# A change to a kernel

A Trainium2 kernel in Tile. Each change is traced through the code before it is run; then its result is given, and at the end why.

## The inputs

From the reference program:

~~~python
kernel_name = 'mk_pixart_seq_d1_seqx_r4_5fe24f'
~~~

The reference program's inputs, by name, type and shape:

~~~text
x: float32 [16, 256, 256]
cond_1024: float32 [16, 256]
ctx_1024: float32 [16, 256, 256]
L0_xcond_W_mod: float32 [256, 1536]
L0_xcond_b_mod: float32 [1536]
L0_xcond_W_qkv: float32 [256, 768]
L0_xcond_b_qkv: float32 [768]
L0_xcond_W_proj: float32 [256, 256]
L0_xcond_b_proj: float32 [256]
L0_xcond_W_qc: float32 [256, 256]
L0_xcond_b_qc: float32 [256]
L0_xcond_W_kvc: float32 [256, 512]
L0_xcond_b_kvc: float32 [512]
L0_xcond_W_cproj: float32 [256, 256]
L0_xcond_b_cproj: float32 [256]
L0_xcond_W_mlp1: float32 [256, 1024]
L0_xcond_b_mlp1: float32 [1024]
L0_xcond_W_mlp2: float32 [1024, 256]
L0_xcond_b_mlp2: float32 [256]
~~~

## The kernel

This version passes the check below. Parts that the changes do not touch are left out, as marked.

~~~python
from collections import defaultdict
from itertools import chain
from contextlib import ExitStack
import concourse.bass as bass
import concourse.tile as tile
from concourse import mybir
from concourse.masks import make_identity
from concourse._compat import with_exitstack
F32 = mybir.dt.float32
F32R = mybir.dt.float32r
AF = mybir.ActivationFunctionType
ALU = mybir.AluOpType
AX = mybir.AxisListType
P = 128
EPS = 1e-6
@with_exitstack
def pixart_block(
    ctx: ExitStack,
    tc: tile.TileContext,
    x, cond, ctxt,
    W_mod, b_mod, W_qkv, W_proj, b_proj, W_qc, W_kvc,
    W_cproj, b_cproj, W_mlp1, W_mlp2, b_mlp2, bias_rows,
    out,
):
    nc = tc.nc
    B, N, H = x.shape
    NH = 16
    HD = H // NH
    SCALE = HD ** -0.5
    NT = N // P
    KC = H // P
    MLP = W_mlp1.shape[1]
    NF = MLP // P
    class InOrder:
        def __init__(self, eng, on):
            self.eng, self.on = eng, on
        def __getattr__(self, op):
            f = getattr(self.eng, op)
            def issue(*a, **k):
                i = f(*a, **k)
                return tc.keep_in_program_order(i) if self.on else i
            return issue
    E_ = {'CUT': 8, 'LN': {'s': 'pool', 'c': 'pool', 'q': 'pool'}, 'ON': (1, 1, 1), 'L0': -16, 'L1': 1, 'S0': -7, 'A0': 0, 'T0': 1, 'S1': 5, 'A1': 7, 'L2': 9, 'T1': 9, 'S2': 32, 'AP': 23, 'DV': (0, 1), 'HP': (1, 0), 'BZ': {}, 'AV': {1: [(1, 2), (1, 3)], 9: [(0, 0), (0, 1)]}, 'AHEAD': (0, 0, 0, 0, 0, 2), 'TW': {(21, 6): 'cb', (23, 5): 'u0', (23, 7): 'u1', (25, 2): 'u2', (27, 3): 'u3', (27, 7): 'h2a', (28, 0): 'l2 h0p u5', (28, 2): 'h1p', (28, 4): 'h3p', (28, 7): 'u4 u6', (29, 0): 'l3d', (29, 1): 'l0', (29, 2): 'l1', (29, 7): 'h5p', (30, 1): 'u7 h6d h7p', (30, 3): 'h4p', (31, 1): 'l4 l6d', (31, 2): 'l5d x2', (31, 4): 'l7', (31, 7): 'b2'}, 'BE': 'G0 av P g0 A1 G1 G2 N1 F7 g1 S0 PF s2 G3 aT aL p2 a2 G4 x3 b3 S1 S2 T2 C r0 G5 S3 G6 S4 s3 CF x4 F8 g2 G7 S5 F9 p3 S6 G8 a3 r1 G9 F10 G10 T3 g3 b4 S7 s4 F11 S8 S9 F12 G11 p4 a4 F13 r2 S10 G12 x5', 'XP': 1, 'IL': 1, 'MF': 0, 'SH': 4, 'RAMP': 1, 'HA': 1, 'MP': 16, 'W': (7, 1, 0, 0), 'PRE': 'load z0kp silu b12 turn brow L0a z0qp L0b b4 L0d T0t hik scale lok sc1 lg L1a b5 T0h L1b T0l ld2 one0 shift b3 K0a bk hiq lc L1d lp L2a K0m loq K0h T1t K0y0p T1h K0l K0x0 bq hiv K0l0 T1l z1qp K0x1 K0l1 Q0a Q0m K1a K0y1p lov Q0h Q0l Q0x1 K1b Q0l0 bv z1kp V0a Q0l1 Q0x0 Q1a Q1b L2b Q1y0 K1x0 V0b K1l b9 Q0y0p Q0y1p Q1l', 'SL': {(-1, 0): 'L2c ld3 K1l0 K1y1', (-1, 1): 'Q1l0 T2t Q1y1 V1a T2h Q1x0 K1l1 K1x1 T2p', (-1, 2): 'wm V1b Q1x1 z2kp vone', (-1, 3): 'ga K1y0', (-1, 4): 'pb M0 Q1l1 ld4 gs L3a', (-1, 5): 'L3b L3p one1', (-1, 6): 'one2 K2a L3c K2m', (-1, 7): 'z2qp mods cb', (0, 0): 'gm lx sp0', (0, 2): 'sp1 sc2', (0, 3): 'sp3', (0, 6): 'sp2', (1, 4): 'sp4'}}
    PE = InOrder(nc.tensor, True)
    ACT, DVE, POOL, SP = (InOrder(e, True) for e in (nc.scalar, nc.vector, nc.gpsimd, nc.sync))
    const = ctx.enter_context(tc.tile_pool(name="const", bufs=1))
    work = ctx.enter_context(tc.tile_pool(name="work", bufs=2))
    dram = ctx.enter_context(tc.tile_pool(name="dram", bufs=2, space=bass.MemoryType.DRAM))
    psum = ctx.enter_context(tc.tile_pool(name="psum", bufs=2, space=bass.MemoryType.PSUM))
    LONG, SHORT = "gen", "tr"
    ps_turn = [0]
    def ps_gen(name, tag=None):
        if tag is None and ps_turn[0] is not None:
            ps_turn[0] ^= 1
            tag = (SHORT, LONG)[ps_turn[0]]
        tag = tag or SHORT
        return psum.tile([P, 512], F32, tag=tag, name=name, bufs=2)
    wz = const.tile([P, P], F32, name="wz")
    DVE.memset(wz, 0.0)
    ident = const.tile([P, P], F32, name="ident")
    make_identity(nc, ident)
    mhalf = const.tile([P, 2], F32, name="mhalf")
    POOL.memset(mhalf, -0.5)
    big = [const.tile([P, 2, 8, N], F32R, name=f"big{i}") for i in range(3)]
    vts = [const.tile([P, NT, NH, 32], F32, name=f"v{i}") for i in range(3)]
    mxs = [const.tile([P, 160], F32, name=f"mx{i}") for i in range(3)]
    for t_ in mxs:
        POOL.memset(t_, 0.0)
    wself = const.tile([P, 16, H], F32R, name="wself")
    ones = const.tile([8, N], F32, name="ones")
    DVE.memset(ones, 1.0)
    BMOD, BQKV, BQC, BKVC, BM1 = 0, 12, 18, 20, 24
    ct_ = work.tile([B, 2, H], F32, tag="qkh", name="c_sb", bufs=3)
    c_sb, th = ct_[:, 0], ct_[:, 1]
    SP.dma_start(c_sb, cond)
    X = {}
    def tok(ap, b):
        return ap[b].rearrange("(t p) h -> p t h", p=P)
    def load_x(b):
        X[b] = work.tile([P, NT, H], F32, tag="x", name=f"x_{b}", bufs=5)
        SP.dma_start(X[b], tok(x, b))
    brow = const.tile([32, P], F32, name="brow")
    def stage(w_ap, c0, name, tag="pt", bufs=5, t=None, q=SP):
        if t is None:
            t = work.tile([P, KC, H], F32, tag=tag, name=name, bufs=bufs)
        q.dma_start(t, w_ap[:, c0:c0 + H].rearrange("(k p) c -> p k c", p=P))
        return t
    def split(hi, lo, src, eng=POOL, hp=0):
        (DVE, POOL, ACT)[E_['HP'][hp]].tensor_copy(hi, src) if E_['HP'][hp] < 2 else ACT.copy(hi, src)
        eng.tensor_tensor(lo, src, hi, ALU.subtract)
    def wtile(name, c):
        return [const.tile([P, KC, c], F32R, name=f"{name}{s}") for s in ("h", "l")]
# ... lines 93 to 95 left out
    cpT = const.tile([P, 12, B], F32, name="cpT")
    bqkv = const.tile([P, 6, B], F32, name="bqkv")
    sc1 = const.tile([P, 2, 2, B], F32, name="sc1")
    bT = const.tile([P, 32], F32, name="bT")
    sT = const.tile([P, KC, B], F32, name="sT")
    cb = const.tile([P, H], F32, name="cb")
    gd = dram.tile([B, 4, H], F32, name="gd", bufs=1)
    cd = dram.tile([1, H], F32, name="cd", bufs=1)
    st = psum.tile([P, 2, 512], F32, tag="st", name="st", bufs=1)
    sp = [psum.tile([P, 512], F32, tag=f"s{r}", name=f"s{r}", bufs=1) for r in range(2)]
# ... lines 106 to 119 left out
    def busy(n, where):
        for _ in range(n):
            PE.matmul(where[:, :P], wz, wz, start=True, stop=True)
    ts = [work.tile([P, 2, KC, H], F32, tag="pt", name=f"wf{i}", bufs=5) for i in range(3)]
    wm0, wm1, wk, wq, wv = (ts[i // 2][:, i % 2] for i in range(5))
    dummy = const.tile([P, 2], F32, name="dummy")
    def f_load():
        X[0] = work.tile([P, NT, H], F32, tag="x", name="x_0", bufs=5)
        ACT.dma_start(X[0], tok(x, 0))
        stage(W_mod, H, "", t=wm1)
        SP.dma_start(brow, bias_rows)
        stage(W_qkv, H, "", t=wk)
        stage(W_mod, 0, "", t=wm0)
        stage(W_qkv, 0, "", t=wq)
        load_x(1)
        stage(W_qkv, 2 * H, "", t=wv)
    def f_silu():
        ACT.activation(dummy, mhalf, AF.Tanh)
        ACT.activation(th, c_sb, AF.Tanh, scale=0.5)
        DVE.scalar_tensor_tensor(th, th, 1.0, c_sb, ALU.add, ALU.mult)
    def f_turn():
        pst = st[:, 1, 480:]
        for k in range(KC):
            PE.transpose(pst[:, k * B:(k + 1) * B], th[:, k * P:(k + 1) * P], ident[:B, :B])
        ACT.mul(sT.rearrange("p k b -> p (k b)"), pst[:, :KC * B], 0.5)
    def f_brow():
        pst = sp[1][:, :32]
        PE.transpose(pst[:, :32], brow, ident[:32, :32])
        ACT.copy(bT, pst[:, :32])
    def f_scale():
        cols(cpT[:, 2:4], [wm1], sT, bT[:, BMOD + 2:BMOD + 4], "scale")
    def f_sc1():
        DVE.tensor_scalar(sc1[:, 0], cpT[:, 2:4], 1.0, None, ALU.add)
    def f_shift():
        cols(cpT[:, 0:2], [wm0], sT, bT[:, BMOD:BMOD + 2], "shift")
    def f_b(i):
        w = (wq, wk, wv)[i]
        cols(bqkv[:, 2 * i:2 * i + 2], [w], cpT, bT[:, BQKV + 2 * i:BQKV + 2 * i + 2], "b" + "qkv"[i])
    def f_hi(i):
        ACT.copy((Wq, Wk, Wv)[i][0], (wq, wk, wv)[i])
    def f_lo(i):
        w = (Wq, Wk, Wv)[i]
        (POOL if i < 2 else DVE).tensor_tensor(w[1], (wq, wk, wv)[i], w[0], ALU.subtract)
    gA = []
    def f_loads_g():
        gb = work.tile([B, 2, 2, H], F32, tag="pt", name="gb", bufs=5)
        gA.extend([gb[:, 0], gb[:, 1], stage(W_mod, 2 * H, "wga", "g", 3)])
        SP.dma_start(gA[1][:, 0], b_mod[2 * H:3 * H].partition_broadcast(B))
    def f_loads_p():
        gA.append(stage(W_proj, 0, "wp_f", "g", 3))
        SP.dma_start(gA[1][:, 1], b_proj.partition_broadcast(B))
    cB = []
    def f_loads_c():
        cB.extend([const.tile([1, H], F32, name="bc"), stage(W_cproj, 0, "wcp_f", "x1", 7)])
        SP.dma_start(cB[0], b_cproj.partition_broadcast(1))
    def f_ga():
        pst = ps_gen("ps_ga")
        for k in range(KC):
            PE.matmul(pst[:B, :H], sT[:, k], gA[2][:, k], start=(k == 0), stop=(k == KC - 1))
        DVE.tensor_tensor(gA[0][:, 0], pst[:B, :H], gA[1][:, 0], ALU.add)
    def f_pb():
        pst = ps_gen("ps_pb")
        for k in range(KC):
            PE.matmul(pst[:B, :H], bqkv[:, 4 + k], gA[3][:, k], start=(k == 0), stop=(k == KC - 1))
        DVE.tensor_tensor(gA[0][:, 1], pst[:B, :H], gA[1][:, 1], ALU.add)
    def f_gs():
        POOL.tensor_tensor(gA[0][:, 1], gA[0][:, 1], gA[0][:, 0], ALU.mult)
        SP.dma_start(gd[:, 0:2], gA[0])
    def f_cb():
        pst = ps_gen("ps_cb")
        for k in range(KC):
            PE.matmul(pst[:1, :H], bT[:, BKVC + 2 + k:BKVC + 3 + k], cB[1][:, k],
                      start=(k == 0), stop=(k == KC - 1))
        DVE.tensor_tensor(cB[0], pst[:1, :H], cB[0], ALU.add)
        SP.dma_start(cd, cB[0])
    def f_loads_x():
        cB.extend([stage(W_kvc, 0, "wkc_f", "g", 3), stage(W_qc, 0, "wqc_f", "c", 2),
                   stage(W_kvc, H, "wvc_f", "x1", 7)])
    def f_split(i):
        w = (Wp, Wkc, Wqc, Wvc, Wcp)[i]
        split(w[0], w[1], (gA, cB, cB, cB, cB)[i][(3, 2, 3, 4, 1)[i]])
    wm = []
    def f_wm():
        wm.extend(stage(W_mod, c * H, f"wmod{c}", "x1", 7) for c in (3, 4))
        gm.append(stage(W_mod, 5 * H, "wmod5", "x1", 7))
        gm.append(work.tile([B, 2, H], F32, tag="x1", name="gB", bufs=7))
        SP.dma_start(gm[1][:, 0], b_mod[5 * H:6 * H].partition_broadcast(B))
        SP.dma_start(gm[1][:, 1], b_mlp2.partition_broadcast(B))
    gm = []
    def f_gm():
        w, gB = gm
        pst = ps_gen("ps_gm")
        for k in range(KC):
            PE.matmul(pst[:B, :H], sT[:, k], w[:, k], start=(k == 0), stop=(k == KC - 1))
        DVE.tensor_tensor(gB[:, 0], pst[:B, :H], gB[:, 0], ALU.add)
        POOL.tensor_tensor(gB[:, 1], gB[:, 1], gB[:, 0], ALU.mult)
        SP.dma_start(gd[:, 2:4], gB)
    def f_mods():
        cols(cpT[:, 6:10], wm, sT, bT[:, BMOD + 6:BMOD + 10], "mods", ps_gen("ps_mods"))
    def f_sc2():
        DVE.tensor_scalar(sc1[:, 1], cpT[:, 8:10], 1.0, None, ALU.add)
    class Box:
        pass
    def layernorm(src, name):
        o = Box()
        def stats():
            o.st = work.tile([P, NT, 6], F32, tag="bnst", name=f"st_{name}")
            for t in range(NT):
                DVE.bn_stats(o.st[:, t], src()[:, t])
        def rstd(power=True):
            o.mv = work.tile([P, NT, 2], F32, tag="bnmv", name=f"mv_{name}")
            for t in range(NT):
                DVE.bn_aggr(o.mv[:, t], o.st[:, t])
            o.rs = work.tile([P, NT], F32, tag="rstd", name=f"rs_{name}")
            if power:
                o.pow()
        def pow():
            POOL.tensor_scalar(o.rs, o.mv[:, :, 1], EPS, None, ALU.add)
            POOL.tensor_tensor(o.rs, o.rs, mhalf, ALU.pow)
        def apply(eng=E_['LN'].get(name[0])):
            o.xn = work.tile([P, NT, H], F32, tag="xn", name=f"xn_{name}", bufs=3)
            for t in range(NT):
                if eng == "act":
                    ACT.activation(o.xn[:, t], src()[:, t], AF.Identity, bias=o.nb[:, t:t + 1],
                                   scale=o.rs[:, t:t + 1])
                else:
                    (DVE if eng == "dve" else POOL).tensor_scalar(
                        o.xn[:, t], src()[:, t], o.mv[:, t, 0:1], o.rs[:, t:t + 1],
                        ALU.subtract, ALU.mult)
        def shift():
            o.nb = work.tile([P, NT], F32, tag="nb", name=f"nb_{name}")
            POOL.tensor_scalar(o.nb, o.mv[:, :, 0], -1.0, None, ALU.mult)
            POOL.tensor_tensor(o.nb, o.nb, o.rs, ALU.mult)
        o.steps, o.pow, o.shift = [stats, rstd, apply], pow, shift
        return o
    def whole(pieces, o):
        for i, p in enumerate(pieces):
            PE.transpose(o.ps[:, i * P:(i + 1) * P], p, ident)
    HALF = 0.53
    def after(name):
        gate = PE.nop()
        tc.add_manual_dep(gate.ins, name, mybir.DependencyInfo(
            mybir.DependencyClass.Sync, mybir.DependencyReason.DATA), reason="one bank, two halves of the array")
    def half_turns(pieces, o):
        done = []
        def half(h):
            rows = slice(64 * h, 64 * h + 64)
            for i, p in enumerate(pieces):
                if i == 0 and done:
                    after(done[0])
                ins = PE.transpose(o.ps[:, i * P + 64 * h:i * P + 64 * h + 64], p[rows], ident[rows, rows])
                if i == len(pieces) - 1:
                    done.append(ins.ins.name)
                yield HALF
        return half(0), half(1)
    def transposed(src, name, scale=None, pool=False, bias=None):
        o = Box()
        def pieces():
            o.ps = ps_gen(f"psT_{name}", SHORT)
            return [src()[:, t, f * P:(f + 1) * P] for f in range(KC) for t in range(NT)]
        def turn():
            whole(pieces(), o)
        def halves():
            return half_turns(pieces(), o)
        def evac():
            y = o.y = work.tile([P, KC, N], F32, tag="y", name=f"y_{name}", bufs=2)
            if scale is None:
                ACT.copy(y.rearrange("p k n -> p (k n)"), o.ps)
            else:
                for f in range(KC):
                    ACT.activation(y[:, f], o.ps[:, f * N:(f + 1) * N], AF.Identity, scale=scale[f],
                                   bias=bias[f] if bias else 0.0)
        def cut():
            hi = work.tile([P, KC, N], F32R, tag="xTh", name=f"xTh_{name}", bufs=5)
            lo = work.tile([P, KC, N], F32R, tag="xTl", name=f"xTl_{name}", bufs=5)
            o.xT = (hi, lo)
            POOL.tensor_copy(hi, o.y)
            POOL.tensor_tensor(lo, o.y, hi, ALU.subtract)
        def high():
            hi = work.tile([P, KC, N], F32R, tag="xTh", name=f"xTh_{name}", bufs=5)
            lo = work.tile([P, KC, N], F32R, tag="xTl", name=f"xTl_{name}", bufs=5)
            o.xT = (hi, lo)
            if scale is None:
                ACT.copy(hi.rearrange("p k n -> p (k n)"), o.ps)
            else:
                for f in range(KC):
                    ACT.activation(hi[:, f], o.ps[:, f * N:(f + 1) * N], AF.Identity, scale=scale[f])
        def low():
            hi, lo = o.xT
            if scale is None:
                DVE.tensor_tensor(lo.rearrange("p k n -> p (k n)"), o.ps,
                                  hi.rearrange("p k n -> p (k n)"), ALU.subtract)
            else:
                for f in range(KC):
                    DVE.scalar_tensor_tensor(lo[:, f], o.ps[:, f * N:(f + 1) * N], scale[f],
                                             hi[:, f], ALU.mult, ALU.subtract)
        def low_pool():
            hi, lo = o.xT
            y = work.tile([P, KC, N], F32, tag="y", name=f"y_{name}", bufs=2)
            if scale is None:
                ACT.copy(y.rearrange("p k n -> p (k n)"), o.ps)
            else:
                for f in range(KC):
                    ACT.activation(y[:, f], o.ps[:, f * N:(f + 1) * N], AF.Identity, scale=scale[f])
            POOL.tensor_tensor(lo, y, hi, ALU.subtract)
        o.parts = [turn, high, low]
        o.low_pool, o.low_dve = low_pool, low
        o.turn, o.high, o.low = turn, high, low_pool if pool else low
        o.halves, o.evac, o.cut = halves, evac, cut
        return o
    def mm3(dst, W, f, xT):
        n = 0
        for k in range(KC):
            for a, b in ((W[0], xT[0]), (W[0], xT[1]), (W[1], xT[0])):
                PE.matmul(dst, a[:, k, f * P:(f + 1) * P], b[:, k],
                          start=(n == 0), stop=(n == 3 * KC - 1))
                n += 1
    def mm3_tok(dst, xT, t, W, kn=KC, start=True, stop=True):
        n = 0
        for k in range(kn):
            for a, b in ((xT[0], W[0]), (xT[0], W[1]), (xT[1], W[0])):
                PE.matmul(dst, a[:, k, t * P:(t + 1) * P], b[:, k],
                          start=(start and n == 0), stop=(stop and n == 3 * kn - 1))
                n += 1
    def lane(o, half):
        rows = slice(half * 64, half * 64 + 64)
# ... lines 346 to 363 left out
    def lane0(x):
        if x:
            x.ps, x.fresh = ps_gen(f"ps_{x.name}", LONG), True
        return lane(x, 0) if x else iter(())
    def lane1(y):
        return lane(y, 1) if y else iter(())
    def take(it, n):
        for _ in range(n):
            yield next(it, 1)
    def beside(a, b):
        ab, at = [chain(*a), chain(*b)], [0, 0]
        while min(at) < 1e9:
            i = at[1] < at[0]
            at[i] += next(ab[i], 1e9)
    def to_stack(W, src, bias, dst, which, name):
# ... lines 379 to 381 left out
        def first():
            o.ps = ps_gen(f"ps_{name}", LONG)
            mm3(o.ps[:, 0:N], W, 0, src.xT)
        def third():
            mm3(o.ps[:, N:], W, 1, src.xT)
        def second():
            third()
            high()
        def high():
            o.hi = work.tile([P, KC, N], F32R, tag="qkh", name=f"h_{name}", bufs=3)
            for f in range(KC):
                ACT.activation(o.hi[:, f], o.ps[:, f * N:(f + 1) * N], AF.Identity, bias=bias[f])
        def low():
            o.lo = work.tile([P, KC, N], F32R, tag="qkl", name=f"l_{name}", bufs=3)
            for f in range(KC):
                DVE.scalar_tensor_tensor(o.lo[:, f], o.ps[:, f * N:(f + 1) * N], bias[f], o.hi[:, f],
                                         ALU.add, ALU.subtract)
        def low_pool():
            o.lo = work.tile([P, KC, N], F32R, tag="qkl", name=f"l_{name}", bufs=3)
            y = work.tile([P, KC, N], F32, tag="A", name=f"y_{name}", bufs=1)
            for f in range(KC):
                ACT.activation(y[:, f], o.ps[:, f * N:(f + 1) * N], AF.Identity, bias=bias[f])
            POOL.tensor_tensor(o.lo, y, o.hi, ALU.subtract)
        def send(f, part, q=SP):
            row = f * 64 + ((0, 3 - lo_row)[part] if part < 2 else lo_row)
            q.dma_start(dst[row:row + 4 * HD - 3:4].bitcast(F32), (o.hi if part < 2 else o.lo)[:, f].bitcast(F32))
        def send_all():
            for part in range(3):
                for f in range(KC):
                    send(f, part)
# ... lines 412 to 414 left out
        o.low_pool = low_pool
        o.high, o.low = high, low
        o.send_high = lambda: [send(f, part) for part in range(2) for f in range(KC)]
        o.send_low = lambda: [send(f, 2) for f in range(KC)]
        o.steps = [first, second, lambda: (low(), send_all())]
        return o
    def to_v(W, src, vt, name):
        o = Box()
        o.W, o.src, o.tok, o.name = W, src, True, f"v_{name}"
        def first():
            o.ps = ps_gen(f"psv_{name}", SHORT)
            mm3_tok(o.ps[:, 0:H], src.xT, 0, W)
        def second():
            mm3_tok(o.ps[:, H:], src.xT, 1, W)
            keep()
        def keep():
            ACT.copy(vt[:, :, :, 0:HD], o.ps.rearrange("p (t h i) -> p t h i", t=NT, h=NH))
        o.steps = [first, second]
        o.keep = keep
        return o
    X1 = {}
    G = {}
    X2d = dram.tile([B, N, H], F32, name="x2d", bufs=1)
    def load(u):
        if u.kind == "s":
            load_x(u.b)
        elif u.kind == "m":
            mlp_load(u.b)
        else:
            u.ct = work.tile([P, NT, H], F32, tag="c", name=f"c_{u.b}")
            SP.dma_start(u.ct, tok(ctxt, u.b))
    def bc_t(ap):
        return ap.unsqueeze(1).to_broadcast([P, NT, H])
    def build_pre(u):
        b = u.b
        u.mx = mxs[u.n % 3]
        if u.kind == "s":
            ln = layernorm(lambda: X[b], f"s{b}")
            u.ln = [ln]
            T = transposed(lambda: ln.xn, f"s{b}", [sc1[:, 0, f, b:b + 1] for f in range(KC)])
# ... lines 455 to 458 left out
        else:
            lc = layernorm(lambda: u.ct, f"c{b}")
            lx = layernorm(lambda: X1[b], f"q{b}")
            u.ln = [lc, lx]
            Tc = transposed(lambda: lc.xn, f"c{b}", pool=True)
            Tx = transposed(lambda: lx.xn, f"q{b}", pool=True)
            u.T = [Tc, Tx]
            u.K = to_stack(Wkc, Tc, [bT[:, BKVC + f:BKVC + f + 1] for f in range(KC)], u.k, 1, f"kc{b}")
            u.Q = to_stack(Wqc, Tx, [bT[:, BQC + f:BQC + f + 1] for f in range(KC)], u.q, 0, f"qc{b}")
            u.V = to_v(Wvc, Tc, u.v, f"c{b}")
    def build_post(u):
        b, name = u.b, f"{u.kind}{u.b}"
        W = Wp if u.kind == "s" else Wcp
        o = Box()
        def begin():
            if u.kind == "c":
                return
            G[b] = work.tile([P, 2, H], F32, tag="g", name=f"g_{b}", bufs=3)
            SP.dma_start(G[b].rearrange("p a h -> p (a h)"),
                         gd[b, 0:2].rearrange("a h -> (a h)").partition_broadcast(P))
        def gate():
            if u.kind == "c":
                return
            o.xg = work.tile([P, NT, H], F32, tag="x1", name=f"xg_{b}", bufs=7)
            POOL.tensor_tensor(o.xg, X[b], bc_t(G[b][:, 1]), ALU.add)
        def pieces(hf):
            o.ps = ps_gen(f"psA{hf}_{name}", SHORT)
            return [u.oT[hf][:, r, t * P:(t + 1) * P] for t in range(NT) for r in range(2)]
        def turn(hf):
            whole(pieces(hf), o)
        def halves(hf):
            return half_turns(pieces(hf), o)
        def norm(hf):
            if hf == 0:
                o.A = work.tile([P, NT, H], F32, tag="A", name=f"A_{name}", bufs=1)
            pv = o.ps.rearrange("p (x h c) -> p x h c", x=4, h=4)
            rc = work.tile([P, 4, 4, 1], F32, tag="rc", name=f"rc{hf}_{name}")
            DVE.reciprocal(rc, pv[:, :, :, HD:HD + 1])
            A = o.A.rearrange("p t (r f) -> p (t r) f", r=2)[:, :, 64 * hf:64 * hf + 64]
            DVE.tensor_tensor(A.rearrange("p x (h i) -> p x h i", h=4),
                              pv[:, :, :, 0:HD], rc.to_broadcast([P, 4, 4, HD]), ALU.mult)
        aT = transposed(lambda: o.A, f"a{name}", pool=True)
        def proj(half):
            if half == 0:
                o.ps = ps_gen(f"psP_{name}")
            for t in range(NT):
                for k in range(KC):
                    for a, b in (((1, 0),) if half else ((0, 0), (0, 1))):
                        PE.matmul(o.ps[:, t * H:(t + 1) * H], aT.xT[a][:, k, t * P:(t + 1) * P], W[b][:, k],
                                  start=(half == t == k == b == 0), stop=(half == 1 and t == NT - 1 and k == KC - 1),
                                  skip_group_check=True)
        def end():
            t1 = work.tile([P, NT, H], F32, tag="t1", name=f"t1_{name}")
            o.t1 = t1
            ACT.copy(t1.rearrange("p t h -> p (t h)"), o.ps)
        def add():
            t1 = o.t1
            if u.kind == "s":
                POOL.tensor_tensor(t1, t1, bc_t(G[b][:, 0]), ALU.mult)
                X1[b] = o.xg
                POOL.tensor_tensor(X1[b], o.xg, t1, ALU.add)
            else:
                POOL.tensor_tensor(t1, t1, X1[b], ALU.add)
                o.out = t1
        def store():
            if u.kind == "c":
                SP.dma_start(tok(X2d, b), o.out)
        def finish():
            o.out = work.tile([P, NT, H], F32, tag="t1", name=f"t1_{name}")
            DVE.tensor_tensor(o.out.rearrange("p t h -> p (t h)"), o.ps,
                              X1[b].rearrange("p t h -> p (t h)"), ALU.add)
            store()
        o.finish = finish
        o.W, o.src, o.tok, o.name = W, aT, True, f"P_{name}"
        o.aT, o.begin, o.gate, o.turn, o.norm, o.proj, o.end, o.add, o.store = aT, begin, gate, turn, norm, proj, end, add, store
        u.post, o.halves, o.n = o, halves, u.n
    def heads(g):
        return [(par, 2 * g + j) for j in range(2) for par in range(2)]
    turn_of_s = [0]
    def side(home, r):
        return home[r] if isinstance(home, (list, tuple)) else home[:, r]
    def s_tile(u, g, par, t, bank=None, home=sp):
# ... lines 541 to 545 left out
        for j in range(2):
            PE.matmul(side(home, bank)[:, j * N:(j + 1) * N],
                      u.q[par * 64:par * 64 + 63, 2 * g + j, t * P:(t + 1) * P],
                      u.k[par * 64:par * 64 + 63, 2 * g + j, :], start=True, stop=True)
            if j == 0:
                yield 1
        mx = u.mx[:, 128 * (g // 2):128 * (g // 2) + 16].rearrange("p (r a t) -> p r a t", r=2, a=4)
        a = slice(2 * (g % 2), 2 * (g % 2) + 2)
        if alone or apart:
            DVE.tensor_reduce(mx[:, par, a, t], side(home, bank).rearrange("p (j n) -> p j n", j=2),
# ... lines 556 to 559 left out
        yield 1
    def m_part(u, hf):
        u.pm = ps_gen(f"psm_{u.n}_{hf}", SHORT)
        PE.transpose(u.pm[:, :P], u.mx[:, 32 * hf:32 * hf + P], ident)
        m_send(u, hf)
    def m_halves(u, hf):
        o = Box()
        o.ps = u.pm = ps_gen(f"psm_{u.n}_{hf}", SHORT)
        return half_turns([u.mx[:, 32 * hf:32 * hf + P]], o)
    def m_send(u, hf):
        m = work.tile([P, P], F32R, tag="m", name=f"m_{u.n}_{hf}", bufs=1)
        at = 96 * hf
        ACT.mul(m[at:at + 16], u.pm[at:at + 16, :P], -1.0)
        SP.dma_start(u.q[63:128:64, 4 * hf:4 * hf + 4, :].bitcast(F32), m[at:at + 16].bitcast(F32))
    def t_part(u, pair, par, st):
        for c in range(NT):
            PE.matmul(side(st, par)[:, c * N:(c + 1) * N],
                      u.k[par * 64:par * 64 + 64, pair, c * P:(c + 1) * P],
                      u.q[par * 64:par * 64 + 64, pair, :], start=True, stop=True)
            if c == 0:
                yield 1
        yield 1
    def exp(u, pair, st):
        u.pt[pair] = work.tile([P, 2, NT, N], F32, tag="pt", name=f"pt_{u.n}_{pair}", bufs=5)
        if isinstance(st, list):
            for r in range(2):
                ACT.activation(u.pt[pair][:, r].rearrange("p c n -> p (c n)"), st[r], AF.Exp, scale=SCALE)
            return
        ACT.activation(u.pt[pair].rearrange("p r c n -> p (r c n)"), st.rearrange("p r n -> p (r n)"),
                       AF.Exp, scale=SCALE)
    later = []
    def exps():
        for f in later:
            f()
        later.clear()
    def in_turn(*pieces):
        for _ in range(2):
            for f in pieces:
                next(f)
    def av_part(u, g):
        if g % 2 == 0:
            u.po = ps_gen(f"o_{u.n}_{g}", SHORT).rearrange("p (g n) -> p g n", g=2)
        for c in range(NT):
            for h in range(4):
                par, pair = g % 2, g // 2 * 4 + h
                PE.matmul(u.po[h * 32:(h + 1) * 32, g % 2], u.v[:, c, par * 8 + pair], u.pt[pair][:, par, c],
                          start=(c == 0), stop=(c == NT - 1), tile_position=(0, h * 32))
        if g % 2 == 1:
            oT = work.tile([P, 2, N], F32, tag="oT", name=f"oT_{u.n}_{g}")
            last = u.n == nu - 1 and g == 3
            (DVE.tensor_copy if last else ACT.copy)(oT.rearrange("p g n -> p (g n)"),
                                                    u.po.rearrange("p g n -> p (g n)"))
            u.oT.append(oT)
# ... lines 613 to 623 left out
        u.oT, u.pt = [], {}
        units.append(u)
    nu = len(units)
    M = {}
    def mlp_load(b):
        m = M[b] = M.get(b) or Box()
        if not hasattr(m, "h"):
            m.h, m.hT, m.kept = {}, {}, []
        m.xt = work.tile([P, NT, H], F32, tag="x" if b > 1 else "c", name=f"x2_{b}", bufs=5 if b > 1 else 2)
        SP.dma_start(m.xt, tok(X2d, b))
        m.ln = layernorm(lambda: m.xt, f"m{b}")
    def mlp_bias(b):
        POOL.tensor_tensor(M[b].xt, M[b].xt, bc_t(cb), ALU.add)
    def mlp_stats(b, power=False):
        M[b].ln.steps[0]()
        M[b].ln.steps[1](power)
    def mlp_apply(b):
        M[b].ln.steps[2]("dve")
    def mlp_gates(b):
        m = M[b]
        m.g = work.tile([P, 2, H], F32, tag="g", name=f"gm_{b}", bufs=3)
        SP.dma_start(m.g.rearrange("p a h -> p (a h)"),
                     gd[b, 2:4].rearrange("a h -> (a h)").partition_broadcast(P))
    def mlp_residual(b):
        m = M[b]
        m.xg = work.tile([P, NT, H], F32, tag="x1", name=f"xmg_{b}", bufs=7)
        DVE.tensor_tensor(m.xg, m.xt, bc_t(m.g[:, 1]), ALU.add)
    def mlp_T(b):
# ... lines 652 to 657 left out
        y = work.tile([P, KC, N], F32, tag="y", name=f"xTf_m{b}", bufs=2)
# ... lines 659 to 670 left out
    TURN = 6
    def mlp_turn(b):
        m = M[b]
        m.z = work.tile([P, 4, KC, NT * 32], F32, tag="xn", name=f"z_{b}", bufs=3)
        m.y = work.tile([P, 4, KC, NT * 32], F32, tag="y", name=f"yT_{b}", bufs=2)
        for t in range(NT):
            DVE.transpose(m.z[:, :, :, 32 * t:32 * t + 32].rearrange("p j k c -> p k j c"),
                          m.ln.xn[:, t].rearrange("p (k c j) -> p k j c", k=KC, j=4))
        for a in range(4):
            SP.dma_start(m.y[:, a].rearrange("p k c -> p (k c)"),
                         m.z[32 * a:32 * a + 32].rearrange("r j k c -> r j (k c)"))
    def mlp_turned(b):
        m = M[b]
        hi, lo = m.xT = (Wkc, Wqc)[b % 2]
        for f in range(KC):
            DVE.tensor_scalar(m.z[:, :, f], m.y[:, :, f], sc1[:, 1, f, b:b + 1],
                              cpT[:, 6 + f, b:b + 1], ALU.mult, ALU.add)
        y = m.z.rearrange("p a k c -> p k a c")
        hi, lo = [w.rearrange("p k (a c) -> p k a c", a=4) for w in (hi, lo)]
        DVE.tensor_copy(hi, y)
        DVE.tensor_tensor(lo, y, hi, ALU.subtract)
    NCH = NF // 2
    def mlp_first(b, c):
        ph = ps_gen(f"ph_{b}_{c}", LONG).rearrange("p (j n) -> p j n", j=2)
        for j in range(2):
            mm3(ph[:, j], W1, 2 * c + j, M[b].xT)
        M[b].h[c] = ph
# ... lines 698 to 700 left out
        def keep():
            kept = park() if callable(park) else park
            for j in range(2):
                f = BM1 + 2 * c + j
                ACT.activation(kept[:, j], o.ps[:, j * N:(j + 1) * N], AF.Identity, bias=bT[:, f:f + 1])
            M[b].h[c] = kept
            M[b].kept.append(c)
        o.high = o.keep = keep
        o.low = o.send_high = o.send_low = lambda: None
        return o
    def ahead_of_mlp(n, b):
        u = Box()
        u.n, u.kind, u.b = n, "m", b
        m = M[b] = M.get(b) or Box()
        if not hasattr(m, "h"):
            m.h, m.hT, m.kept = {}, {}, []
        return u
    def mlp_gelu(b, c):
# ... lines 719 to 722 left out
        hf, hh, hl = [work.tile([P, 2, N], t, tag=tag, name=f"{n}_{b}_{c}", bufs=bufs)
# ... lines 724 to 737 left out
    def mlp_second(b, c):
# ... lines 739 to 743 left out
        if done:
            t1 = work.tile([P, NT, H], F32, tag="t1", name=f"mt_{b}")
            y = work.tile([P, NT, H], F32, tag="x1", name=f"y_{b}", bufs=7)
# ... lines 747 to 764 left out
    def tail_word(w):
# ... lines 766 to 772 left out
        if c == "u":
            if j < 4:
                wf[j] = stage(W_mlp1, j * H, f"w1_{j}", "x")
            else:
                wf[j] = work.tile([P, 2, H], F32, tag="x", name=f"w2_{j}", bufs=5)
# ... lines 778 to 787 left out
    at = defaultdict(list)
    u0, u1 = units[:2]
    def one_rows(i):
        for par in range(2):
            SP.dma_start(big[i][par * 64 + 63:par * 64 + 64, 1].bitcast(F32), ones)
    u2 = units[2]
    word = {}
# ... lines 795 to 805 left out
    for n, v in (("0", u0), ("1", u1), ("2", u2)):
        word["T" + n + "t"], word["T" + n + "h"], word["T" + n + "l"] = v.T[0].parts
        word["T" + n + "p"] = v.T[0].low_pool
        for c in "KQ":
            o = getattr(v, c)
            word[c + n + "l"] = o.parts[2]
            word[c + n + "m"], word[c + n + "h"] = o.third, o.high
            word[c + n + "p"] = o.low_pool
            for f in range(KC):
                for q, k in enumerate("xyl"):
                    word[f"{c}{n}{k}{f}"] = lambda o=o, q=q, f=f: o.send(f, q)
                    word[f"{c}{n}{k}{f}p"] = lambda o=o, q=q, f=f: o.send(f, q, POOL)
            word[c + n + "s"] = lambda o=o: [o.send(f, q) for f in range(KC) for q in range(3)]
    for n in range(2):
# ... lines 820 to 825 left out
    for n in range(3):
        for h, c in enumerate("qk"):
            for e, q in (("", DVE), ("p", POOL)):
                word[f"z{n}{c}{e}"] = lambda n=n, h=h, q=q: q.memset(big[n][:, h].bitcast(F32), 0.0)
    for n in range(40):
        word[f"b{n}"] = lambda n=n: busy(n, sp[0])
        word[f"d{n}"] = lambda n=n: busy(n, ps_gen("ps_warm", SHORT))
        word[f"c{n}"] = lambda n=n: busy(n, st[:, 1])
    for n in (2, 3, 4):
        word[f"ld{n}"] = lambda n=n: load(units[n])
    u3 = units[3]
    for k, f in zip("abpc", (u3.ln[0].steps[0], lambda: u3.ln[0].steps[1](False), u3.ln[0].pow, u3.ln[0].steps[2])):
        word["L3" + k] = f
    word["M0"] = lambda: m_part(u0, 0)
    for i in range(5):
        word[f"sp{i}"] = lambda i=i: f_split(i)
    word["vone"] = lambda: [POOL.memset(v[:, :, :, HD:], 1.0) for v in vts]
    for n, f in (("load", f_load), ("silu", f_silu), ("turn", f_turn), ("brow", f_brow),
                 ("scale", f_scale), ("sc1", f_sc1), ("shift", f_shift),
                 ("lg", f_loads_g), ("lp", f_loads_p), ("lc", f_loads_c), ("lx", f_loads_x),
                 ("ga", f_ga), ("pb", f_pb), ("gs", f_gs), ("cb", f_cb),
                 ("wm", f_wm), ("mods", f_mods), ("sc2", f_sc2), ("gm", f_gm)):
        word[n] = f
# ... lines 849 to 853 left out
    for p, ws in E_['SL'].items():
        at[p] += [word[w] for w in ws.split()]
    ACT.on, POOL.on, SP.on = E_['ON']
    tail = []
    for i in range(3):
        b = i if i < 2 else 0
        u = ahead_of_mlp(nu + i, b)
        u.T, u.ln = [], []
# ... lines 862 to 867 left out
        def park(i, c):
            tag = places[i][c]
            if isinstance(tag, tuple):
                return lambda: work.tile([P, 2, N], F32, tag=tag[0], name=f"hk_{i}_{c}", bufs=tag[1])
            return tag if tag is None else vts[2].rearrange("p t (a h) i -> p t a (h i)", a=2)[:, tag]
        u.K = to_hidden(b, 0 if i < 2 else 3, M[b].src, park(i, 0))
        if i < 2:
            u.Q, u.V = to_hidden(b, 1, M[b].src, park(i, 1)), to_hidden(b, 2, M[b].src, park(i, 2))
        tail.append(u)
    def unit(n):
        return units[n] if 0 <= n < nu else None
    def later_unit(n):
        return tail[n - nu] if nu <= n < nu + len(tail) else unit(n)
    def visit(n, k, home=sp):
        v, e = unit(n + 1), k
        s = t = none
        if v:
            s = [s_tile(v, e // 2, par, e % 2, par, home) for par in range(2)]
        if n >= 0:
            bank = sp if n == nu - 1 and k % 2 else st
            t = [t_part(units[n], k, par, bank) for par in range(2)]
            later.append(lambda: exp(units[n], k, bank))
        return s, t
    none = (), ()
    PLAN = [
        ("kh", "s t m1", "m1 t s", "m1s kH E o1 add gate kl"),
        ("c1", "s t Q12", "t P2 s P10", "L1 ld kL E"),
        ("", "s t T pe A1 V3", "s t Q4 T A1 Q1", "hadd E L2 Te Tc c2"),
        ("", "s t V9", "Q1 t s Q6", "E n1"),
        ("qh store", "s t", "s t qH", "E L3 o0 ql qL"),
        ("", "t s a E m0 K6", "t s V4 a m0 V2", "ae ac m0s e5 lc s1"),
        ("", "s t K1 A0 K5 U E", "V2 t s V4 U A0", "begin e6 Vk Ue s6"),
        ("", "s t P12", "K2 t s K1 K9", "E n0 Uc s7 e7"),
    ]
    lanes = {}
    def beat(n, k):
        if n < 0:
            s, t = visit(n, k, (st, sp)[k % 2])
            beside([s[0]], [s[1]])
            return
        cur, prev, nxt = unit(n), unit(n - 1), unit(n + 1)
        q2, q3, q4 = (v if v and v.n >= m else None
                      for v, m in zip(map(later_unit, (n + 2, n + 3, n + 4)), (1, 2, 3)))
        p1, p2, p3 = (v and v.post for v in map(unit, (n - 1, n - 2, n - 3)))
        whole_p = prev and prev.n == nu - 2
        if p2 and p2.n > nu - 3:
            p2 = None
        if p3 and p3.n > nu - 4:
            p3 = None
        lc = q4 if q4 and q4.kind == "c" else None
        ls = q4 if q4 and q4.kind in ("s", "m") and q4.ln else None
        lx = q3 if q3 and q3.kind == "c" else None
        late = lx and lx.b in (0, B - 2, B - 1)
        early = lc if lc and lc.b not in (0, B - 2, B - 1) else None
        c5 = unit(n + 5)
        ln = lambda v, i: lambda *a: v.ln[i].steps
        def attention(v, hf):
            if v:
                av_part(v, 2 * hf)
                av_part(v, 2 * hf + 1)
        on = lambda v, f: f if v else lambda: None
        T1 = lx and (lx.T[1],)
        do = {
            "E": exps, "o1": lambda: attention(prev, 1), "o0": lambda: attention(cur, 0),
            "kh": on(q2, lambda: q2.K.high()), "kl": on(q2, lambda: q2.K.low()),
            "kH": on(q2, lambda: q2.K.send_high()), "kL": on(q2, lambda: q2.K.send_low()),
            "qh": on(q2 and hasattr(q2, "Q"), lambda: q2.Q.high()), "ql": on(q2 and hasattr(q2, "Q"), lambda: q2.Q.low()),
            "qH": on(q2 and hasattr(q2, "Q"), lambda: q2.Q.send_high()), "qL": on(q2 and hasattr(q2, "Q"), lambda: q2.Q.send_low()),
            "Vk": on(q2 and hasattr(q2, "V"), lambda: q2.V.keep()),
            "m1s": lambda: m_send(cur, 1), "m0s": on(nxt, lambda: m_send(nxt, 0)),
            "Te": on(q3 and q3.T, lambda: q3.T[0].evac()), "Tc": on(q3 and q3.T, lambda: q3.T[0].cut()),
            "Ue": on(lx, lambda: lx.T[1].evac()), "Uc": on(lx, lambda: lx.T[1].cut()),
            "ae": on(p1, lambda: p1.aT.evac()), "ac": on(p1, lambda: p1.aT.cut()),
            "n1": on(p1, lambda: p1.norm(1)), "n0": lambda: cur.post.norm(0),
            "pe": on(p2, lambda: p2.end()), "hadd": on(p2 and (p2.n == nu - 3), lambda: (p2.add(), p2.store())),
            "add": on(p3, lambda: p3.add()), "gate": on(p1, lambda: p1.gate()),
            "store": on(p3, lambda: p3.store()), "begin": lambda: cur.post.begin(),
            "ld": on(ls and n > 0, lambda: load(ls)),
            "lc": on(c5 and c5.kind == "c", lambda: load(c5)),
            "c1": on(lc, lambda: lc.ln[0].steps[0]()),
            "c2": on(lc or ls and ls.kind == "m", lambda: [f() for f in lc.ln[0].steps[1:]] if lc else mlp_bias(ls.b)),
            "s1": on(ls, lambda: ls.ln[0].steps[0]()),
            "s6": on(ls, lambda: ls.ln[0].steps[1]()),
            "s7": on(ls, lambda: ls.ln[0].steps[2]()),
            "e5": on(early, lambda: early.ln[1].steps[0]()),
            "e6": on(early, lambda: early.ln[1].steps[1]()),
            "e7": on(early, lambda: early.ln[1].steps[2]()),
            "L1": on(late, lambda: lx.ln[1].steps[0]()), "L2": on(late, lambda: (lx.ln[1].steps[1](), lx.ln[1].shift())),
            "L3": on(late, lambda: lx.ln[1].steps[2]("act")),
        }
        turn = {
            "m1": lambda: m_halves(cur, 1), "m0": on(nxt, lambda: m_halves(nxt, 0)),
            "T": on(q3 and q3.T, lambda: q3.T[0].halves()),
            "U": on(lx, lambda: lx.T[1].halves()),
            "A1": on(p1, lambda: p1.halves(1)), "A0": lambda: cur.post.halves(0),
            "a": on(p1, lambda: p1.aT.halves()),
        }
        on_x = {"Q": (q2, "Q"), "V": (q2, "V"), "K": (q3, "K"), "P": (None if whole_p else p1, None)}
        on_y = {"Q": (q2, "Q"), "V": (q2, "V"), "K": (q3, "K"), "P": (p2, None)}
        def piece(word, i, visits, made):
# ... lines 968 to 981 left out
            else:
                if word not in made:
                    made[word] = turn[word]() or none
                yield from made[word][i]
        before, x, y, then = PLAN[k]
# ... lines 987 to 996 left out
    for n in range(-1, nu):
        ACT.on = E_['ON'][0] or n >= nu - 1
        for k in range(8):
            beat(n, k)
            for f in at[n, k]:
                f()
            for w in E_['TW'].get((n, k), "").split():
                tail_word(w)
    last, o, q = units[-1], units[-1].post, units[-2].post
    chunks = [(b, c) for b in range(B) for c in range(NCH)]
    M[0].h[3] = tail[2].K.ps.rearrange("p (j n) -> p j n", j=2)
    for b in range(2):
        M[b].xT = M[b].src.xT
    done = {
        "av": lambda: (av_part(last, 2), av_part(last, 3)), "P": lambda: (q.proj(0), q.proj(1)), "PF": q.finish,
        "A1": lambda: o.turn(1), "N1": lambda: o.norm(1), "aT": o.aT.turn, "aL": lambda: (o.aT.high(), o.aT.low_dve()),
        "C": lambda: (o.proj(0), o.proj(1)), "CF": o.finish,
    }
    ACT.on = True
    for w in E_['BE'].split():
        done[w]() if w in done else tail_word(w)
    for i, (b, c) in list(enumerate(chunks))[12:]:
        ACT.on = i < E_['AP']
# ... lines 1020 to 1054 left out
_P = 'L0_xcond_'
_INS = ['x', 'cond_1024', 'ctx_1024'] + [_P + n for n in (
    'W_mod', 'b_mod', 'W_qkv', 'W_proj', 'b_proj', 'W_qc', 'W_kvc',
    'W_cproj', 'b_cproj', 'W_mlp1', 'W_mlp2', 'b_mlp2')] + ['bias_rows']
_OUTS = [((16, 256, 256), 'float32')]
def _layout(inputs):
    import numpy as _np
    def heads_inner(a):
        s = a.shape
        return a.reshape(s[:-1] + (s[-1] // 128, 8, 16)).swapaxes(-1, -2).reshape(s)
# ... lines 1065 to 1072 left out
def kernel(**inputs):
# ... lines 1074 to 1080 left out
    for name, a in _layout(inputs).items():
        arrays[f"in_{name}_dram"] = a
        args.append(nc.dram_tensor(f"in_{name}_dram", a.shape, _mybir.dt.from_np(a.dtype), kind="ExternalInput").ap())
    for i, (shape, dtype) in enumerate(_OUTS):
        dt = _mybir.dt.from_np(_np.dtype(dtype))
        args.append(nc.dram_tensor(f"out_{i}_dram", shape, dt, kind="ExternalOutput").ap())
# ... lines 1087 to 1091 left out
~~~

## The check

Each version is built for the chip and then run in the instruction-level simulator with its race detector on. The run must end, and the outputs must be finite and agree with the reference within bounds. A version can fail by a data race, a semaphore race, a deadlock, NaN or inf, wrong values, a read of memory that it has not written, or a refusal by the build. The simulator fills memory that was never written with NaN and refuses most reads of bytes that still belong to an earlier tile. Tile gives a tile its slot at its first write; tiles of one tag take their slots in the order in which the code first writes them, while other ready work may be reordered; a deadlock over slots is found when the kernel is built.

## Change 1, to the kernel above

~~~diff
--- before.py
+++ after.py
@@ -428,7 +428,7 @@
             mm3_tok(o.ps[:, H:], src.xT, 1, W)
             keep()
         def keep():
-            ACT.copy(vt[:, :, :, 0:HD], o.ps.rearrange("p (t h i) -> p t h i", t=NT, h=NH))
+            ACT.copy(vt[:, :, :, 0:32:2], o.ps.rearrange("p (t h i) -> p t h i", t=NT, h=NH))
         o.steps = [first, second]
         o.keep = keep
         return o
@@ -481,23 +481,26 @@
                 return
             o.xg = work.tile([P, NT, H], F32, tag="x1", name=f"xg_{b}", bufs=7)
             POOL.tensor_tensor(o.xg, X[b], bc_t(G[b][:, 1]), ALU.add)
-        def pieces(hf):
-            o.ps = ps_gen(f"psA{hf}_{name}", SHORT)
-            return [u.oT[hf][:, r, t * P:(t + 1) * P] for t in range(NT) for r in range(2)]
-        def turn(hf):
-            whole(pieces(hf), o)
-        def halves(hf):
-            return half_turns(pieces(hf), o)
-        def norm(hf):
+        def lift(hf):
             if hf == 0:
-                o.A = work.tile([P, NT, H], F32, tag="A", name=f"A_{name}", bufs=1)
-            pv = o.ps.rearrange("p (x h c) -> p x h c", x=4, h=4)
-            rc = work.tile([P, 4, 4, 1], F32, tag="rc", name=f"rc{hf}_{name}")
-            DVE.reciprocal(rc, pv[:, :, :, HD:HD + 1])
-            A = o.A.rearrange("p t (r f) -> p (t r) f", r=2)[:, :, 64 * hf:64 * hf + 64]
-            DVE.tensor_tensor(A.rearrange("p x (h i) -> p x h i", h=4),
-                              pv[:, :, :, 0:HD], rc.to_broadcast([P, 4, 4, HD]), ALU.mult)
-        aT = transposed(lambda: o.A, f"a{name}", pool=True)
+                o.N = work.tile([P, 2, N], F32, tag="A", name=f"N_{name}", bufs=1)
+                o.S = work.tile([P, 32], F32, tag="rc", name=f"S_{name}")
+            rows = slice(64 * hf, 64 * hf + 64)
+            SP.dma_start(o.S[rows], u.oT[hf][1:128:32].rearrange("h r (j e) -> h (r j) e", e=32))
+            SP.dma_start(o.N[rows].rearrange("p r n -> p (r n)"), u.oT[hf][0:127:2].rearrange("p r n -> p (r n)"))
+        def recip():
+            DVE.reciprocal(o.S, o.S)
+        def put():
+            o.rd = dram.tile([P, 32], F32, tag="rd", name=f"rd_{name}", bufs=3)
+            SP.dma_start(o.rd, o.S)
+        def get():
+            o.R = work.tile([P, 2, N], F32, tag="y", name=f"R_{name}", bufs=2)
+            SP.dma_start(o.R.rearrange("p r n -> p (r n)"),
+                         o.rd.rearrange("(a j) e -> a (j e)", j=16).unsqueeze(1).to_broadcast([8, 16, 512]))
+        def norm(eng=POOL):
+            eng.tensor_tensor(o.N, o.N, o.R, ALU.mult)
+            aT.y = o.N
+        aT = transposed(None, f"a{name}", pool=True)
         def proj(half):
             if half == 0:
                 o.ps = ps_gen(f"psP_{name}")
@@ -530,8 +533,9 @@
             store()
         o.finish = finish
         o.W, o.src, o.tok, o.name = W, aT, True, f"P_{name}"
-        o.aT, o.begin, o.gate, o.turn, o.norm, o.proj, o.end, o.add, o.store = aT, begin, gate, turn, norm, proj, end, add, store
-        u.post, o.halves, o.n = o, halves, u.n
+        o.lift, o.recip, o.put, o.get = lift, recip, put, get
+        o.aT, o.begin, o.gate, o.norm, o.proj, o.end, o.add, o.store = aT, begin, gate, norm, proj, end, add, store
+        u.post, o.n = o, u.n
     def heads(g):
         return [(par, 2 * g + j) for j in range(2) for par in range(2)]
     turn_of_s = [0]
@@ -839,7 +843,7 @@
     word["M0"] = lambda: m_part(u0, 0)
     for i in range(5):
         word[f"sp{i}"] = lambda i=i: f_split(i)
-    word["vone"] = lambda: [POOL.memset(v[:, :, :, HD:], 1.0) for v in vts]
+    word["vone"] = lambda: [POOL.memset(v[:, :, :, 1:32:2], 1.0) for v in vts]
     for n, f in (("load", f_load), ("silu", f_silu), ("turn", f_turn), ("brow", f_brow),
                  ("scale", f_scale), ("sc1", f_sc1), ("shift", f_shift),
                  ("lg", f_loads_g), ("lp", f_loads_p), ("lc", f_loads_c), ("lx", f_loads_x),
@@ -890,14 +894,14 @@
         return s, t
     none = (), ()
     PLAN = [
-        ("kh", "s t m1", "m1 t s", "m1s kH E o1 add gate kl"),
-        ("c1", "s t Q12", "t P2 s P10", "L1 ld kL E"),
-        ("", "s t T pe A1 V3", "s t Q4 T A1 Q1", "hadd E L2 Te Tc c2"),
-        ("", "s t V9", "Q1 t s Q6", "E n1"),
-        ("qh store", "s t", "s t qH", "E L3 o0 ql qL"),
-        ("", "t s a E m0 K6", "t s V4 a m0 V2", "ae ac m0s e5 lc s1"),
-        ("", "s t K1 A0 K5 U E", "V2 t s V4 U A0", "begin e6 Vk Ue s6"),
-        ("", "s t P12", "K2 t s K1 K9", "E n0 Uc s7 e7"),
+        ("kh", "s t m1", "m1 t s", "m1s kH E o1 d1 add gate kl"),
+        ("c1", "s t Q12", "t P2 s P10", "L1 ld kL E rc rw"),
+        ("", "s t T pe V3", "s t Q4 T Q1", "hadd E L2 Te Tc c2 rr"),
+        ("", "s t V9", "Q1 t s Q6", "E"),
+        ("qh store", "s t", "s t qH", "E L3 o0 ql qL ym"),
+        ("", "t s E m0 K6", "t s V4 m0 V2", "ac m0s e5 lc s1"),
+        ("", "s t K1 K5 U E", "V2 t s U V4", "begin e6 d0 Vk Ue s6"),
+        ("", "s t P12", "K2 t s K1 K9", "E Uc s7 e7"),
     ]
     lanes = {}
     def beat(n, k):
@@ -937,8 +941,9 @@
             "m1s": lambda: m_send(cur, 1), "m0s": on(nxt, lambda: m_send(nxt, 0)),
             "Te": on(q3 and q3.T, lambda: q3.T[0].evac()), "Tc": on(q3 and q3.T, lambda: q3.T[0].cut()),
             "Ue": on(lx, lambda: lx.T[1].evac()), "Uc": on(lx, lambda: lx.T[1].cut()),
-            "ae": on(p1, lambda: p1.aT.evac()), "ac": on(p1, lambda: p1.aT.cut()),
-            "n1": on(p1, lambda: p1.norm(1)), "n0": lambda: cur.post.norm(0),
+            "d1": on(p1, lambda: p1.lift(1)), "d0": lambda: cur.post.lift(0),
+            "rc": on(p1, lambda: p1.recip()), "rw": on(p1, lambda: p1.put()), "rr": on(p1, lambda: p1.get()),
+            "ym": on(p1, lambda: p1.norm()), "ac": on(p1, lambda: p1.aT.cut()),
             "pe": on(p2, lambda: p2.end()), "hadd": on(p2 and (p2.n == nu - 3), lambda: (p2.add(), p2.store())),
             "add": on(p3, lambda: p3.add()), "gate": on(p1, lambda: p1.gate()),
             "store": on(p3, lambda: p3.store()), "begin": lambda: cur.post.begin(),
@@ -959,8 +964,6 @@
             "m1": lambda: m_halves(cur, 1), "m0": on(nxt, lambda: m_halves(nxt, 0)),
             "T": on(q3 and q3.T, lambda: q3.T[0].halves()),
             "U": on(lx, lambda: lx.T[1].halves()),
-            "A1": on(p1, lambda: p1.halves(1)), "A0": lambda: cur.post.halves(0),
-            "a": on(p1, lambda: p1.aT.halves()),
         }
         on_x = {"Q": (q2, "Q"), "V": (q2, "V"), "K": (q3, "K"), "P": (None if whole_p else p1, None)}
         on_y = {"Q": (q2, "Q"), "V": (q2, "V"), "K": (q3, "K"), "P": (p2, None)}
@@ -1009,7 +1012,7 @@
         M[b].xT = M[b].src.xT
     done = {
         "av": lambda: (av_part(last, 2), av_part(last, 3)), "P": lambda: (q.proj(0), q.proj(1)), "PF": q.finish,
-        "A1": lambda: o.turn(1), "N1": lambda: o.norm(1), "aT": o.aT.turn, "aL": lambda: (o.aT.high(), o.aT.low_dve()),
+        "A1": lambda: o.lift(1), "N1": lambda: (o.recip(), o.put()), "aT": o.get, "aL": lambda: (o.norm(), o.aT.cut()),
         "C": lambda: (o.proj(0), o.proj(1)), "CF": o.finish,
     }
     ACT.on = True
~~~

### Trace

1. Hunks in order.
 - `keep`: V goes to the even columns of `vt`.
 - `build_post`: `pieces/turn/halves/norm` go. `lift`, `recip`, `put`, `get` and a new `norm` arrive. Tag "A" holds `o.N`, "rc" holds `o.S` [128,32], "y" holds `o.R`, and a new DRAM tag "rd" has 3 buffers.
 - The export line drops `o.turn` and `o.halves`.
 - `vone`: the ones go to odd columns.
 - `PLAN`: `A0`, `A1`, `a`, `ae`, `n0`, `n1` leave. `d0`, `d1`, `rc`, `rw`, `rr`, `ym` enter, and in row 6 `U` moves ahead of `V4` on the y side.
 - `do` and `turn` follow. The ending's `A1`, `N1`, `aT`, `aL` are rebound.

2. V layout. `vt[:, :, :, 0:32:2]` has 16 columns, matching i=16 in the PSUM view; `1:32:2` has the other 16. Every column is therefore written before `av_part` takes all 32 as stationary. The output has dims t, h, i with steps 512, 32, 2, all inside a partition, which is legal for ScalarE. The memset on POOL is to SBUF. The two writers touch disjoint words. No other printed line depends on V occupying columns 0 to 15, since `park` overwrites the buffer through a rearranged view.

3. What is in oT? `av_part` writes `u.po[h*32:(h+1)*32, g%2]`, with par = g%2 and pair = 4·hf+h. So partition 32h+2i, side r, token n holds value i, and 32h+1 holds the sum.
 `u.oT[hf][0:127:2]` gives 64 partitions, index 16h+i, going to rows 64hf+16h+i of `o.N`: [64,512] against [64,512].
 The old A put feature f = 64hf+16h+i inside chunk r, then transposed it. So `aT` wanted partition 64hf+16h+i with k=r, and `o.N[:, r, n]` is exactly that. The feature order is unchanged.

4. Sums. `[1:128:32]` picks partitions 1, 33, 65, 97. `h (r j) e` is [4,16,32] = 2048 elements into `o.S[rows]` [64,32] = 2048. Row 64hf+16h+8r+j, column e, is token 32j+e. r steps 256 and j steps 32 with 8 of them, so (r j) is a uniform step.
 `rd` viewed `(a j) e -> a (j e)` gives a = 4hf+h and 512 = r·256+token. Broadcast 16 times, its row 16a+i is 64hf+16h+i. R therefore matches N: head 5 (hf=1, h=1), i=3 lands on partition 83 in both.

5. Is a DMA between [8,16,512] and [128,512] well addressed? The Trainium skill's DMA page warns that a later dim stepping partitions on the SBUF side mis-addresses. Here the destination is `p (r n)` with partitions in dim 0, and the three-dim side is DRAM. For `lift`, the source's dim 0 steps partitions and later dims stay in the row. `mlp_turn` likewise pairs [128,128] with [32,4,128], so the builder takes unequal shapes of equal count. A source may repeat.

6. Order of the chain, unit n:
 - k=4 `o0` appends oT[0]; k=6 `d0`.
 - Unit n+1: k=0 `o1` then `d1`; k=1 `rc rw`; k=2 `rr`; k=4 `ym`; k=5 `ac`; k=7 `P12`.
 For n=0, p1 is None and the `on` guards skip. In the last trip `d0` runs on cur, then the ending runs `av`, `A1` (lift 1), `N1` (recip, put), `aT` (get), `aL` (norm, cut), `C`. Every read follows its write in code, and Tile supplies the semaphores, including SBUF to DRAM to SBUF. `recip` covers 128 rows, all filled by the two lifts.

7. Slots. "A" has one: `o.N` of unit n is last read by `cut` at n+1, k=5, and unit n+1's `d0` comes at k=6, so there is no overlap. "rc" has two: S lives from k=6 to the next unit's k=1. "oT" has two: each is copied out soon after it is written. "rd" has three and is read one beat later.
 "y" has two: in beat 2 `Te Tc` finish before `rr`; R is last read at k=4; `Ue` comes at k=6. In the ending `get` precedes `norm` by one word. Two earlier y tiles whose readers lie after `aL` would be needed for a cycle. `mlp_T` and `tail_word` are partly left out; no printed line shows that.

8. Can the halves of a turn now meet in one bank? `half_turns` gates only when `if i == 0 and done` holds, so the first half must be entirely issued before the second starts. `beside` advances the side with the smaller time.
 - Row 6, x: s 2, t 2, K1, K5, so U starts at 10. y: V2, t 2, s 2, so U runs from 6 to 8.12, its last issue at 7.59. y finishes first and x is gated.
 - Row 2: x T runs 4 to 6.12; y T starts at 8 after s, t, Q4.
 - Row 5: x m0 at 4, a single piece; y m0 at 8.
 - Row 0 is untouched.
 An absent lane is padded with 1, so the counts hold. A missing s occurs only at the last n, where T, U and m0 are absent too. `s_tile` and `piece` are partly left out, though a two-unit s fits its two `yield 1`.

9. Totals: V3+V9 on x and V4+V2+V2+V4 on y remain 12 and 12; K is 6+1+5 and 2+1+9. So `Vk`, `kh` and `P` still see finished lanes. Tag "tr" only loses tiles. The gate of U still names an issued transpose.

10. Operands. `norm` on POOL reads and writes SBUF only, fp32, in place at identical addresses. `recip` is DVE, SBUF. `cut` reads `o.y`, now set by `aT.y = o.N` before `ac` at k=5, and shapes [P,2,N] and [P,KC,N] agree. `transposed(None, …)` never calls src, as `turn` and `halves` of aT are gone from PLAN and from the ending. No printed line still uses `post.turn` or `post.halves`.

11. Space: "rc" grows from 64 to 128 bytes per slot, two slots. Weight tiles are left out, so a total cannot be formed; growth is small.

12. Weighing: layout, ordering, slots and half-turn gating all close. The riskiest new access is the broadcast read of `rd` into `o.R`; it closes by `(a j) e -> a (j e)` with j=16 matching the 16 rows per head. Remaining risk is the "y" slots in the unseen tail and the moved `U`. The forecast is a pass.

Verdict before the run: it passes the check (chance of passing: 80 in 100).

### Result

The version passed the check.

## Why change 1 passed

A near version failed with a data race:

~~~text
PsumBankConflict: PSUM bank conflict (core 0): PE WRITE(psT_q0_1766) and the earlier PE WRITE(psT_q0_1766) both use PSUM bank 5, partitions 0-31, and nothing orders them: the earlier instruction is PE instruction #934 and engine PE is only synchronized with PE instructions through #900. PSUM collision: two Tensor Engine matmuls from different row tiles (stationary operands at SBUF partitions 0 and 64, tiling mode 64x128) write the same PSUM bank quadrant (partitions 0-127 and 0-127) without ordering. The PE array runs different row tiles of one tiling mode concurrently; on trn2 this is NRT error 1004 (PSUM_COLLISION) at 4 or more fp32 columns per matmul and silently wrong sums at 1-2 columns [cut]
~~~

From that version to this one:

~~~diff
--- before.py
+++ after.py
@@ -901,5 +901,5 @@
         ("qh store", "s t", "s t qH", "E L3 o0 ql qL ym"),
         ("", "t s E m0 K6", "t s V4 m0 V2", "ac m0s e5 lc s1"),
-        ("", "s t K1 K5 U E", "V2 t s V4 U", "begin e6 d0 Vk Ue s6"),
+        ("", "s t K1 K5 U E", "V2 t s U V4", "begin e6 d0 Vk Ue s6"),
         ("", "s t P12", "K2 t s K1 K9", "E Uc s7 e7"),
     ]
~~~

The easiest place to break is row 6 of `PLAN`, where both halves of the `U` turn write one PSUM tile from different row tiles. Only `if i == 0 and done: after(done[0])` orders them. It emits a gate only if the other half has already issued its last transpose.

The old row kept that true by spacing. On x, `A0` (4 × 0.53 = 2.12) stood before `K5`, so U began at 12.12, while y's U ran from 10 with its last issue at 11.59. Deleting `A0` puts x's U at 2+2+1+5 = 10. The near version's `V2 t s V4 U` also reaches U at 2+2+2+4 = 10. `beside` then issues the first transpose of each half with `done` still empty, so neither is gated.

That is the message: two writes to `psT_q0_1766`, the tile of `Tx` that `U` turns, from SBUF partitions 0 and 64, unordered. The PSUM page states the rule too: different row tiles may not access one bank at the same time.

With `V2 t s U V4`, y's U issues at 6 to 7.59, and x's first transpose at 10 finds `done` filled. The lane costs rest on left-out `lane` and `piece`, but the one-line difference and its message bear them out.

On a chip. No chip run of this version is shown, and a pass in the simulator leaves that open.

The trace in hindsight. Step 8 decided it: it asked whether the halves can now meet and recounted U as x from 10, y from 6 with the last issue at 7.59; both recount correctly. It did not work out the old row's 12.12 against 10, which shows why U had to move.

One slip in step 8: "Row 0 is untouched"; row 0's last string gains `d1`, though its two lanes are the same.

The layout sums in steps 3 and 4 recount (partition 83 from both sides), as do the 12 and 12 lane totals in step 9. Steps 7, 8 and 11 leaned on left-out `mlp_T`, `tail_word`, `s_tile`, `piece` and weight tiles; the pass settles the "y" slot doubt and the space doubt for this build.

To carry over. When words are removed from or moved in an interleaved schedule, recompute when each half of a split transpose issues. A gate emitted only after the other half has finished issuing disappears silently if both halves start together in one PSUM bank.
